# A change to a kernel

A Trainium2 kernel in Tile for eight cores. Each change is traced through the code before it is run; then its result is given, and at the end why.

## The inputs

From the reference program:

~~~python
kernel_name = 'mk_xattn_ffn_d1_seqx_r8_c86f24'
~~~

The reference program's inputs, by name, type and shape, before any split over the cores:

~~~text
x: bfloat16 [16, 128, 256]
ctx_1024: bfloat16 [16, 128, 128]
fside_BxSx2_0: bfloat16 [16, 128, 2]
L0_xattn_Wq: bfloat16 [256, 256]
L0_xattn_Wkv: bfloat16 [128, 512]
L0_xattn_Wout: bfloat16 [256, 256]
L0_xattn_bout: bfloat16 [256]
L0_ffn_gate_w: bfloat16 [256, 8]
L0_ffn_gate_b: bfloat16 [8]
L0_ffn_w1: bfloat16 [8, 256, 1024]
L0_ffn_b1: bfloat16 [8, 1024]
L0_ffn_w2: bfloat16 [8, 1024, 256]
L0_ffn_b2: bfloat16 [8, 256]
~~~

## The kernel

This version passes the check below.

~~~python
import numpy as np
import ml_dtypes
import concourse.bass as bass
import concourse.tile as tile
from concourse import mybir
BF = mybir.dt.bfloat16
F32 = mybir.dt.float32
I32 = mybir.dt.int32
I16 = mybir.dt.int16
U32 = mybir.dt.uint32
ACTF = mybir.ActivationFunctionType
ALU = mybir.AluOpType
ENG = mybir.EngineType
ALL = ("core_a", "core_b", "hbm")
T = 256
OFF = 256
SCALE = float(1.0 / np.sqrt(8.0))
SAFE = 60.0
BOUT = 8
def input_shard_spec():
    return {
        "x": (ALL, None, None),
        "ctx_1024": (ALL, None, None),
        "fside_BxSx2_0": (ALL, None, None),
    }
def _constants():
    p = np.arange(128)
    ident = np.eye(128)
    before = (p[:, None] < p[None, :]).astype(np.float64) - OFF * ident
    hsel = (p[:, None] // 8 == np.arange(-48, 64)[None, :]).astype(np.float64)
    headmask = ((p[:, None] % 32) // 8 == np.arange(4)[None, :]).astype(np.float64)
    cb = np.concatenate([ident, before, hsel, headmask], axis=1).astype(ml_dtypes.bfloat16)
    expand = np.zeros((16, 2, 2, 128))
    for c in range(2):
        for b in range(2):
            for d in range(128):
                pf = (d % 8) // 2
                sign = 1.0 if c == 0 or d % 2 == 1 else -1.0
                expand[c * 8 + b * 4 + pf, c, b, d] = sign
    expand = expand.reshape(16, 512).astype(ml_dtypes.bfloat16)
    turn = np.zeros((2, 2, 4, 2))
    turn[0, :, :, 0] = 1.0 / (2 * np.pi)
    turn[0, :, :, 1] = 0.01 / (2 * np.pi)
    turn[1, 0] = 0.25
    cf = np.concatenate([turn.reshape(-1), np.arange(8), [-0.5, -0.5]])
    cf = np.broadcast_to(cf, (128, cf.size)).astype(np.float32)
    cf = np.ascontiguousarray(cf).view(ml_dtypes.bfloat16)
    return np.ascontiguousarray(np.concatenate([cf, cb], axis=1)), expand
def kernel(tc, ins, outs):
    nc = tc.nc
    out = outs[0]
    cb_np, ex_np = _constants()
    cb_d = nc.inline_tensor(cb_np, name="const_bf")
    ex_d = nc.inline_tensor(ex_np, name="const_ex")
    mm = nc.tensor.matmul
    V, S, P, G = nc.vector, nc.scalar, nc.tensor, nc.gpsimd
    with (
        tc.sbuf_pool(name="sb", bufs=1) as sb,
        tc.sbuf_pool(name="wk", bufs=2) as wk,
        tc.psum_pool(name="pb", bufs=2) as pbig,
        tc.psum_pool(name="pq", bufs=2) as pq,
        tc.psum_pool(name="pm0", bufs=1) as pm0,
        tc.psum_pool(name="pm1", bufs=1) as pm1,
        tc.manual_schedule(engines={ENG.PE, ENG.Activation, ENG.DVE, ENG.Pool, ENG.SP}),
    ):
        def m0(shape, name, dtype=F32):
            return pm0.tile(shape, dtype, name=name, tag="m0")
        def big(shape, name, dtype=F32):
            return pbig.tile(shape, dtype, name=name, tag="big")
        def m1(shape, name, dtype=F32):
            return pm1.tile(shape, dtype, name=name, tag="m1")
        warm_t = sb.tile([128, 512], BF, name="warm_t")
        V.memset(warm_t[:], 0.0)
        x = sb.tile([128, 2, 256], BF, name="x")
        nc.sync.dma_start(out=x[:], in_=ins["x"].rearrange("b p d -> p b d"))
        pos = sb.tile([128, 4], BF, name="pos")
        nc.sync.dma_start(out=pos[:].rearrange("p (b q) -> p b q", b=2),
                          in_=ins["fside_BxSx2_0"].rearrange("b p d -> p b d"))
        cb = sb.tile([128, 84 + 372], BF, name="cb")
        nc.sync.dma_start(out=cb[:], in_=cb_d[:, :])
        wq = sb.tile([128, 2, 256], BF, name="wq")
        nc.sync.dma_start(out=wq[:], in_=ins["L0_xattn_Wq"].rearrange("(c p) n -> p c n", p=128))
        wkv = sb.tile([128, 512], BF, name="wkv")
        nc.sync.dma_start(out=wkv[:], in_=ins["L0_xattn_Wkv"][:, :])
        ctx = sb.tile([128, 2, 128], BF, name="ctx")
        nc.sync.dma_start(out=ctx[:], in_=ins["ctx_1024"].rearrange("b p d -> p b d"))
        ex = sb.tile([16, 2, 2, 128], BF, name="ex")
        nc.sync.dma_start(out=ex[:].rearrange("p a b d -> p (a b d)"), in_=ex_d[:, :])
        wo = sb.tile([128, 2, 256], BF, name="wo")
        nc.sync.dma_start(out=wo[:], in_=ins["L0_xattn_Wout"].rearrange("(c p) n -> p c n", p=128))
        ones = sb.tile([128, 128], BF, name="ones")
        G.memset(ones[:], 1.0)
        onesf = sb.tile([64, 1], F32, name="onesf")
        G.memset(onesf[:], 1.0)
        b1 = sb.tile([128, 128], BF, name="b1")
        G.memset(b1[:], 0.0)
        b2 = sb.tile([128, 256], BF, name="b2")
        G.memset(b2[:], 0.0)
        vaug = sb.tile([128, 2, 32, 9], BF, name="vaug")
        V.memset(vaug[:, :, :, 8:9], 1.0)
        gw = sb.tile([128, 2, 8], BF, name="gw")
        gb = sb.tile([128, 8], BF, name="gb")
        boc = sb.tile([128, 2], BF, name="boc")
        G.dma_start(out=gw[:], in_=ins["L0_ffn_gate_w"].rearrange("(c p) n -> p c n", p=128))
        G.dma_start(out=boc[:], in_=ins["L0_xattn_bout"].rearrange("(c p) -> p c", p=128))
        G.dma_start(out=gb[:], in_=ins["L0_ffn_gate_b"][:].unsqueeze(0).to_broadcast([128, 8]))
        G.dma_start(out=b2[BOUT:BOUT + 1, :], in_=ins["L0_xattn_bout"][:].unsqueeze(0))
        nc.sync.dma_start(out=b1[0:64, :], in_=ins["L0_ffn_b1"].rearrange("e (c f) -> (e c) f", f=128))
        nc.sync.dma_start(out=b2[0:8, :], in_=ins["L0_ffn_b2"][:, :])
        w1 = sb.tile([128, 8, 2, 1024], BF, name="w1")
        w2 = sb.tile([128, 8, 8, 256], BF, name="w2")
        for e in range(8):
            nc.sync.dma_start(out=w1[:, e], in_=ins["L0_ffn_w1"][e].rearrange("(c p) f -> p c f", p=128))
            nc.sync.dma_start(out=w2[:, e], in_=ins["L0_ffn_w2"][e].rearrange("(c p) d -> p c d", p=128))
        turn_m = cb[:, 0:32].bitcast(F32)
        turn_a = cb[:, 32:64].bitcast(F32)
        iota8 = cb[:, 64:80].bitcast(F32)
        mhalf = cb[:, 80:84].bitcast(F32)
        ident = cb[:, 84:212]
        before = cb[:, 212:340]
        hsel = cb[:, 340:452]
        hmask = cb[:, 452:456]
        def warm(n, alloc):
            w_p = alloc([128, 512], "w_p")
            for _ in range(n):
                mm(w_p[:], lhsT=warm_t[:, 0:128], rhs=warm_t[:], start=True, stop=True)
        junk = sb.tile([128, 4], F32, name="junk")
        S.activation(out=junk[:, 0:1], in_=warm_t[:, 0:1], func=ACTF.Sin)
        warm(6, m0)
        st = sb.tile([128, 2, 6], F32, name="st")
        mv = sb.tile([128, 2, 2], F32, name="mv")
        rstd = sb.tile([128, 2], F32, name="rstd")
        xn = sb.tile([128, 2, 256], BF, name="xn")
        for b in range(2):
            V.bn_stats(out=st[:, b], in_=x[:, b])
        for b in range(2):
            V.bn_aggr(out=mv[:, b], in_=st[:, b])
        u = sb.tile([128, 16], F32, name="u")
        ui = sb.tile([128, 16], I32, name="ui")
        V.tensor_tensor(out=u[:].rearrange("p (c q f) -> p c q f", c=2, q=4),
                        in0=pos[:].unsqueeze(1).unsqueeze(3).to_broadcast([128, 2, 4, 2]),
                        in1=turn_m.rearrange("p (c q f) -> p c q f", c=2, q=4), op=ALU.mult)
        G.tensor_scalar(out=rstd[:], in0=mv[:, :, 1], scalar1=1e-5, scalar2=None, op0=ALU.add)
        G.tensor_tensor(out=rstd[:], in0=rstd[:], in1=mhalf, op=ALU.pow)
        V.tensor_tensor(out=u[:], in0=u[:], in1=turn_a, op=ALU.add)
        V.tensor_copy(out=ui[:], in_=u[:])
        V.tensor_tensor(out=u[:], in0=u[:], in1=ui[:], op=ALU.subtract)
        V.scalar_tensor_tensor(out=u[:], in0=u[:], scalar=0.5, in1=u[:], op0=ALU.is_gt, op1=ALU.subtract)
        wqs = sb.tile([128, 2, 128, 2], BF, name="wqs")
        wks = sb.tile([128, 128, 2], BF, name="wks")
        wqv = wq[:].rearrange("p c (n t) -> p c n t", t=2)
        wkv_ = wkv[:, 0:256].rearrange("p (n t) -> p n t", t=2)
        cs = sb.tile([128, 16], BF, name="cs")
        for t in range(2):
            S.copy(out=wqs[:, :, :, t], in_=wqv[:, :, :, 1 - t])
        xT = sb.tile([128, 2, 2, 128], BF, name="xT")
        xT_p = m1([128, 4, 128], "xT_p", BF)
        for b in range(2):
            for c in range(2):
                P.transpose(xT_p[:, 2 * b + c], x[:, b, c * 128:(c + 1) * 128], ident)
        S.activation(out=cs[:], in_=u[:], func=ACTF.Sin, scale=-6.283184)
        gmid_p = m0([128, 8], "gmid_p")
        for c in range(2):
            mm(gmid_p[:], lhsT=ones[:], rhs=gw[:, c], start=c == 0, stop=c == 1)
        cm = sb.tile([128, 8], F32, name="cm")
        V.tensor_scalar(out=cm[:], in0=gmid_p[:], scalar1=1.0 / 256, scalar2=None, op0=ALU.mult)
        for t in range(2):
            G.tensor_copy(out=wks[:, :, t], in_=wkv_[:, :, 1 - t])
        hm4 = sb.tile([128, 4, 128], BF, name="hm4")
        G.tensor_copy(out=hm4[:], in_=hmask.unsqueeze(2).to_broadcast([128, 4, 128]))
        bor = sb.tile([128, 2, 128], BF, name="bor")
        G.tensor_copy(out=bor[:], in_=boc[:].unsqueeze(2).to_broadcast([128, 2, 128]))
        brow = sb.tile([128, 128], BF, name="brow")
        G.tensor_copy(out=brow[:], in_=ident[:, BOUT:BOUT + 1].to_broadcast([128, 128]))
        iota = sb.tile([128, 2 * T], I16, name="iota")
        G.iota(iota[:], pattern=[[1, 2 * T]], base=-OFF, channel_multiplier=0)
        slots = sb.tile([128, T], BF, name="slots")
        G.tensor_copy(out=slots[:], in_=iota[:, 0:T])
        wqsf = wqs[:].rearrange("p c n t -> p c (n t)")
        wksf = wks[:].rearrange("p n t -> p (n t)")
        for b in range(2):
            V.tensor_scalar(out=xn[:, b], in0=x[:, b], scalar1=mv[:, b, 0:1], scalar2=rstd[:, b:b + 1],
                            op0=ALU.subtract, op1=ALU.mult)
        gwf = sb.tile([128, 2, 8], F32, name="gwf")
        gwp = sb.tile([128, 2, 2, 8], BF, name="gwp")
        warm(2, big)
        csT_p = m0([16, 128], "csT_p", BF)
        P.transpose(csT_p[:], cs[:], ident)
        csT = sb.tile([16, 128], BF, name="csT")
        S.copy(out=csT[:], in_=csT_p[:])
        xnT = sb.tile([128, 2, 2, 128], BF, name="xnT")
        xnT_p = [pbig.tile([128, 2, 128], BF, name=f"xnT_p{b}", tag="big") for b in range(2)]
        ctxT = sb.tile([128, 2, 128], BF, name="ctxT")
        tab = sb.tile([128, 2, 2, 128], BF, name="tab")
        for c in range(2):
            P.transpose(xnT_p[0][:, c], xn[:, 0, c * 128:(c + 1) * 128], ident)
        V.tensor_copy(out=xnT[:, 0], in_=xnT_p[0][:])
        V.tensor_copy(out=xT[:].rearrange("p b c t -> p (b c t)"), in_=xT_p[:].rearrange("p a t -> p (a t)"))
        ctxT_p = m0([128, 2, 128], "ctxT_p", BF)
        for b in range(2):
            P.transpose(ctxT_p[:, b], ctx[:, b], ident)
        S.copy(out=ctxT[:], in_=ctxT_p[:])
        tab_t = pbig.tile([128, 2, 512], F32, name="tab_p", tag="big")
        tab_p = [tab_t[:, b, 0:256].rearrange("p (c t) -> p c t", c=2) for b in range(2)]
        for c in range(2):
            mm(tab_p[0][:, c], lhsT=ex[:, c, 0], rhs=csT[:], start=True, stop=True)
        S.copy(out=tab[:, :, 0], in_=tab_p[0])
        for c in range(2):
            P.transpose(xnT_p[1][:, c], xn[:, 1, c * 128:(c + 1) * 128], ident)
        V.tensor_copy(out=xnT[:, 1], in_=xnT_p[1][:])
        warm(1, m0)
        for c in range(2):
            mm(tab_p[1][:, c], lhsT=ex[:, c, 1], rhs=csT[:], start=True, stop=True)
        S.copy(out=tab[:, :, 1], in_=tab_p[1])
        S.activation(out=junk[:, 1:2], in_=warm_t[:, 0:1], func=ACTF.Exp)
        rot = [[sb.tile([128, 2, 128], BF, name=f"rot{b}{c}") for c in range(2)] for b in range(2)]
        bd = [[sb.tile([128, 4, 128], BF, name=f"bd{b}{c}") for c in range(2)] for b in range(2)]
        pt = [[sb.tile([128, 16, 128], BF, name=f"pt{b}{c}") for c in range(2)] for b in range(2)]
        sq = [[sb.tile([128, 2, 128], BF, name=f"sq{b}{c}") for c in range(2)] for b in range(2)]
        qkp = {}
        def project(b, c):
            qk_p = qkp[b, c] = pq.tile([128, 2, 2, 128], F32, name="qk_p", tag="qk")
            for s, wq_ in enumerate((wq[:], wqsf)):
                for kc in range(2):
                    mm(qk_p[:, s, 0], lhsT=wq_[:, kc, c * 128:(c + 1) * 128], rhs=xnT[:, b, kc],
                       start=kc == 0, stop=kc == 1)
            for s, wk_ in enumerate((wkv[:, 0:256], wksf)):
                mm(qk_p[:, s, 1], lhsT=wk_[:, c * 128:(c + 1) * 128], rhs=ctxT[:, b], start=True, stop=True)
        rt = {}
        def rope_mult(b, c):
            t1 = rt[b, c] = wk.tile([128, 2, 2, 128], BF, name="t1")
            V.tensor_tensor(out=t1[:], in0=qkp[b, c][:],
                            in1=tab[:, :, b].unsqueeze(2).to_broadcast([128, 2, 2, 128]), op=ALU.mult)
        def rope_add(b, c):
            t1 = rt[b, c]
            V.tensor_tensor(out=rot[b][c][:], in0=t1[:, 0], in1=t1[:, 1], op=ALU.add)
        def rope_spread(b, c):
            V.tensor_tensor(out=bd[b][c][:], in0=rot[b][c][:, 0].unsqueeze(1).to_broadcast([128, 4, 128]),
                            in1=hm4[:], op=ALU.mult)
            G.tensor_tensor(out=sq[b][c][:], in0=rot[b][c][:], in1=rot[b][c][:], op=ALU.mult)
        def scores(i):
            b, c, g2 = i // 4, i // 2 % 2, i % 2
            s_p = pbig.tile([128, 2, 512], F32, name="s_p", tag="big")
            for gg in range(2):
                g = 2 * g2 + gg
                mm(s_p[:, gg], lhsT=rot[b][c][32 * g:32 * g + 32, 1],
                   rhs=bd[b][c][32 * g:32 * g + 32].rearrange("p j t -> p (j t)"), start=True, stop=True)
            S.activation(out=pt[b][c][:, 8 * g2:8 * g2 + 8].rearrange("p h t -> p (h t)"),
                         in_=s_p[:].rearrange("p a n -> p (a n)"), func=ACTF.Exp, scale=SCALE)
        def value_projection(b):
            v_p = m1([128, 256], "v_p")
            mm(v_p[:], lhsT=ctxT[:, b], rhs=wkv[:, 256:512], start=True, stop=True)
            return v_p
        def value_copy(b, v_p):
            V.tensor_copy(out=vaug[:, b, :, 0:8], in_=v_p[:].rearrange("p (h d) -> p h d", d=8))
        project(0, 0)
        rope_mult(0, 0)
        rope_add(0, 0)
        project(0, 1)
        woT_p = m1([128, 2, 2, 128], "woT_p", BF)
        for c in range(2):
            for i in range(2):
                P.transpose(woT_p[:, c, i], wo[:, i, c * 128:(c + 1) * 128], ident)
        warm(5, m0)
        woT = sb.tile([128, 2, 256], BF, name="woT")
        S.copy(out=woT[:].rearrange("p c n -> p (c n)"), in_=woT_p[:].rearrange("p c i n -> p (c i n)"))
        V.tensor_tensor(out=gwf[:], in0=gw[:], in1=cm[:].unsqueeze(1).to_broadcast([128, 2, 8]), op=ALU.subtract)
        rope_spread(0, 0)
        V.tensor_copy(out=gwp[:, 0], in_=gwf[:])
        scores(0)
        rope_mult(0, 1)
        V.tensor_tensor(out=gwp[:, 1], in0=gwf[:], in1=gwp[:, 0], op=ALU.subtract)
        rope_add(0, 1)
        rope_spread(0, 1)
        scores(1)
        project(1, 0)
        v_p = value_projection(0)
        warm(1, m0)
        scores(2)
        scores(3)
        project(1, 1)
        rope_mult(1, 0)
        value_copy(0, v_p)
        rope_add(1, 0)
        rope_spread(1, 0)
        wgp = sb.tile([128, 2, 2, 8], BF, name="wgp")
        wg_p = m1([128, 2, 8], "wg_p")
        for i in range(2):
            k = 0
            for hl in range(2):
                for c in range(2):
                    mm(wg_p[:, i], lhsT=woT[:, c, i * 128:(i + 1) * 128], rhs=gwp[:, hl, c], start=k == 0, stop=k == 3)
                    k += 1
        scores(4)
        rope_mult(1, 1)
        V.tensor_copy(out=wgp[:, 0], in_=wg_p[:])
        scores(5)
        rope_add(1, 1)
        V.tensor_tensor(out=wgp[:, 1], in0=wg_p[:], in1=wgp[:, 0], op=ALU.subtract)
        warm(1, m0)
        x2, ap, att, aT = [], {}, {}, {}
        xn2 = [sb.tile([128, 256], BF, name=f"xn2_{b}") for b in range(2)]
        eg = [sb.tile([128, 2, 16], BF, name=f"eg{b}") for b in range(2)]
        wt = [sb.tile([128, 2], F32, name=f"wt{b}") for b in range(2)]
        dl = [sb.tile([128, 1], F32, name=f"dl{b}") for b in range(2)]
        lgs = {}
        x2s = sb.tile([128, 2, 256], F32, name="x2s")
        def values(b, c, alloc=m0):
            a_p = ap[b, c] = alloc([128, 16, 9], "a_p")
            for h in range(16):
                mm(a_p[:, h], lhsT=pt[b][c][:, h], rhs=vaug[:, b, 16 * c + h], start=True, stop=True)
        def weigh_values(b, c):
            a_p = ap[b, c]
            rec = wk.tile([128, 16], F32, name="rec")
            V.reciprocal(out=rec[:], in_=a_p[:, :, 8])
            att[b, c] = wk.tile([128, 16, 8], BF, name="att")
            V.tensor_tensor(out=att[b, c][:], in0=a_p[:, :, 0:8], in1=rec[:].unsqueeze(2).to_broadcast([128, 16, 8]),
                            op=ALU.mult)
        def turned(b, c):
            aT_p = m1([128, 128], "aT_p", BF)
            P.transpose(aT_p[:], att[b, c][:].rearrange("p h d -> p (h d)"), ident)
            aT[b, c] = wk.tile([128, 128], BF, name="aT")
            V.tensor_copy(out=aT[b, c][:], in_=aT_p[:])
        def base(b):
            x2t = pq.tile([128, 264], F32, name=f"x2_{b}", tag="qk")
            x2.append(x2t[:, 0:256])
            lgs[b] = x2t[:, 256:264]
        def base_mm(b):
            mm(x2[b], lhsT=ident, rhs=x[:, b], start=True, stop=False, skip_group_check=True)
            mm(x2[b], lhsT=brow[:], rhs=b2[:], start=False, stop=False, skip_group_check=True)
        def gate_base(b):
            for hl in range(2):
                for c in range(2):
                    for l in (xT[:, b, c], bor[:, c]):
                        mm(lgs[b], lhsT=l, rhs=gwp[:, hl, c], start=False, stop=False, skip_group_check=True)
        def project_out(b, c):
            mm(x2[b], lhsT=aT[b, c][:], rhs=wo[:, c], start=False, stop=c == 1, skip_group_check=True)
        def gate_out(b, c):
            for hl in range(2):
                mm(lgs[b], lhsT=aT[b, c][:], rhs=wgp[:, hl, c], start=False, stop=c == 1 and hl == 1,
                   skip_group_check=True)
        far, isfar = {}, sb.tile([64, 1], F32, name="isfar")
        afar = sb.tile([1, 1], I32, name="afar")
        def lengths():
            far["p"] = m0([64, 2, 256], "far_p")
            for b in range(2):
                for c in range(2):
                    i = 2 * b + c
                    mm(far["p"][:, 0], lhsT=hsel[:, 48 - 16 * i:112 - 16 * i], rhs=sq[b][c][:].rearrange("p a t -> p (a t)"),
                       start=i == 0, stop=i == 3)
        def longest():
            mx = wk.tile([64, 2], F32, name="mx")
            V.reduce_max(out=mx[:], in_=far["p"][:, 0].rearrange("p (a t) -> p a t", a=2), axis=mybir.AxisListType.X)
            V.tensor_scalar(out=isfar[:], in0=mx[:, 0:1], scalar1=mx[:, 1:2], scalar2=(SAFE / SCALE) ** 2,
                            op0=ALU.mult, op1=ALU.is_gt)
        def any_far():
            mm(far["p"][0:1, 1, 0:1], lhsT=isfar[:], rhs=onesf[:], start=True, stop=True)
        st2 = [sb.tile([128, 6], F32, name=f"st2_{b}") for b in range(2)]
        mv2 = [sb.tile([128, 2], F32, name=f"mv2_{b}") for b in range(2)]
        rs2 = [sb.tile([128, 1], F32, name=f"rs2_{b}") for b in range(2)]
        nm2 = [sb.tile([128, 1], F32, name=f"nm2_{b}") for b in range(2)]
        lg = [sb.tile([128, 8], F32, name=f"lg{b}") for b in range(2)]
        top = [sb.tile([128, 8], F32, name=f"top{b}") for b in range(2)]
        tix = [sb.tile([128, 8], U32, name=f"tix{b}") for b in range(2)]
        def norm(b):
            V.bn_stats(out=st2[b][:], in_=x2[b])
            V.bn_aggr(out=mv2[b][:], in_=st2[b][:])
        def inverse_std(b):
            G.tensor_scalar(out=rs2[b][:], in0=mv2[b][:, 1:2], scalar1=1e-5, scalar2=None, op0=ALU.add)
            G.tensor_tensor(out=rs2[b][:], in0=rs2[b][:], in1=mhalf[:, 0:1], op=ALU.pow)
        def logit(b):
            V.scalar_tensor_tensor(out=lg[b][:], in0=lgs[b], scalar=rs2[b][:], in1=gb[:], op0=ALU.mult, op1=ALU.add)
        def largest(b):
            V.max(out=top[b][:], in_=lg[b][:])
        def winners(b):
            V.max_index(out=tix[b][:], in_max=top[b][:], in_values=lg[b][:])
        def choose(b):
            i8 = iota8.unsqueeze(1).to_broadcast([128, 2, 8])
            t2 = tix[b][:, 0:2].unsqueeze(2).to_broadcast([128, 2, 8])
            V.tensor_tensor(out=eg[b][:, :, 0:8], in0=i8, in1=t2, op=ALU.is_equal)
            V.tensor_tensor(out=eg[b][:, :, 8:16], in0=i8, in1=t2, op=ALU.is_gt)
        def normalise(b):
            G.tensor_scalar(out=nm2[b][:], in0=mv2[b][:, 0:1], scalar1=-1.0, scalar2=rs2[b][:], op0=ALU.mult, op1=ALU.mult)
            S.activation(out=xn2[b][:], in_=x2[b], func=ACTF.Identity, scale=rs2[b][:], bias=nm2[b][:])
            S.copy(out=x2s[:, b], in_=x2[b])
        def margin(b):
            G.tensor_tensor(out=dl[b][:], in0=top[b][:, 0:1], in1=top[b][:, 1:2], op=ALU.subtract)
        def weigh_experts(b):
            th = wk.tile([128, 1], F32, name="th")
            S.activation(out=th[:], in_=dl[b][:], func=ACTF.Tanh, scale=0.5)
            G.tensor_scalar(out=wt[b][:, 0:1], in0=th[:], scalar1=0.5, scalar2=0.5, op0=ALU.mult, op1=ALU.add)
            G.tensor_scalar(out=wt[b][:, 1:2], in0=th[:], scalar1=-0.5, scalar2=0.5, op0=ALU.mult, op1=ALU.add)
        values(0, 0)
        rope_spread(1, 1)
        v_p = value_projection(1)
        scores(6)
        weigh_values(0, 0)
        for b in range(2):
            base(b)
            base_mm(b)
            gate_base(b)
        value_copy(1, v_p)
        turned(0, 0)
        values(0, 1)
        weigh_values(0, 1)
        scores(7)
        gate_out(0, 0)
        project_out(0, 0)
        turned(0, 1)
        values(1, 0)
        weigh_values(1, 0)
        S.activation(out=junk[:, 2:3], in_=warm_t[:, 0:1], func=ACTF.Gelu_apprx_tanh)
        values(1, 1, big)
        gate_out(0, 1)
        project_out(0, 1)
        weigh_values(1, 1)
        norm(0)
        inverse_std(0)
        turned(1, 0)
        lengths()
        longest()
        turned(1, 1)
        gate_out(1, 0)
        project_out(1, 0)
        gate_out(1, 1)
        project_out(1, 1)
        any_far()
        warm(2, big)
        logit(0)
        V.tensor_copy(out=afar[:], in_=far["p"][0:1, 1, 0:1])
        V.bn_stats(out=st2[1][:], in_=x2[1])
        largest(0)
        V.bn_aggr(out=mv2[1][:], in_=st2[1][:])
        inverse_std(1)
        winners(0)
        def exact():
            rots = sb.tile([128, 4, 2, 128], BF, name="rots")
            atts = sb.tile([128, 4, 128], BF, name="atts")
            hots = sb.tile([16, 16, 128], BF, name="hots")
            for b in range(2):
                for c in range(2):
                    V.tensor_copy(out=rots[:, 2 * b + c], in_=rot[b][c][:])
            V.tensor_scalar(out=hots[:], in0=ident[0:16, 0:16].unsqueeze(2).to_broadcast([16, 16, 128]), scalar1=-1.0,
                            scalar2=None, op0=ALU.mult)
            with tc.For_i(0, 4) as i:
                r = wk.tile([128, 2, 128], BF, name="r")
                V.tensor_copy(out=r[:], in_=rots[:, bass.ds(i, 1)].rearrange("p o a t -> p (o a) t"))
                va = wk.tile([128, 16, 9], BF, name="va")
                V.tensor_copy(out=va[:], in_=vaug[:].rearrange("p b h d -> p (b h) d")[:, bass.ds(i * 16, 16)])
                sp = [wk.tile([128, 4, 128], BF, name=f"sp{a}") for a in range(2)]
                for a in range(2):
                    V.tensor_tensor(out=sp[a][:], in0=r[:, a].unsqueeze(1).to_broadcast([128, 4, 128]), in1=hm4[:],
                                    op=ALU.mult)
                mx = wk.tile([128, 16], F32, name="rowmax")
                for g2 in range(2):
                    s_p = big([128, 8, 128], "s_p")
                    for gg in range(2):
                        g = slice(64 * g2 + 32 * gg, 64 * g2 + 32 * gg + 32)
                        mm(s_p[:, 4 * gg:4 * gg + 4], lhsT=r[g, 0], rhs=sp[1][g], start=True, stop=True)
                    V.reduce_max(out=mx[:, 8 * g2:8 * g2 + 8], in_=s_p[:], axis=mybir.AxisListType.X)
                mxb = wk.tile([128, 16], BF, name="mxb")
                V.tensor_copy(out=mxb[:], in_=mx[:])
                mx_p = m1([16, 128], "mx_p", BF)
                P.transpose(mx_p[:], mxb[:], ident)
                mxT = wk.tile([16, 128], BF, name="mxT")
                V.tensor_copy(out=mxT[:], in_=mx_p[:])
                less = wk.tile([16, 16, 128], BF, name="less")
                V.tensor_tensor(out=less[:], in0=mxT[:].unsqueeze(1).to_broadcast([16, 16, 128]), in1=hots[:], op=ALU.mult)
                pe = wk.tile([128, 16, 128], BF, name="pe")
                for g2 in range(2):
                    s_p = big([128, 8, 128], "s_p")
                    for gg in range(2):
                        h = 8 * g2 + 4 * gg
                        g = slice(8 * h, 8 * h + 32)
                        mm(s_p[:, 4 * gg:4 * gg + 4], lhsT=r[g, 1], rhs=sp[0][g], start=True, stop=False)
                        mm(s_p[:, 4 * gg:4 * gg + 4], lhsT=ones[0:16], rhs=less[:, h:h + 4], start=False, stop=True)
                    S.activation(out=pe[:, 8 * g2:8 * g2 + 8], in_=s_p[:], func=ACTF.Exp, scale=SCALE)
                a_p = m1([128, 16, 9], "a_p")
                for h in range(16):
                    mm(a_p[:, h], lhsT=pe[:, h], rhs=va[:, h], start=True, stop=True)
                rec = wk.tile([128, 16], F32, name="rec")
                V.reciprocal(out=rec[:], in_=a_p[:, :, 8])
                V.tensor_tensor(out=atts[:, bass.ds(i, 1)].rearrange("p o (h d) -> p (o h) d", d=8), in0=a_p[:, :, 0:8],
                                in1=rec[:].unsqueeze(2).to_broadcast([128, 16, 8]), op=ALU.mult)
            S.activation(out=junk[:, 3:4], in_=warm_t[:, 0:1], func=ACTF.Gelu_apprx_tanh)
            for b in range(2):
                base_mm(b)
                gate_base(b)
                for c in range(2):
                    aT_p = m1([128, 128], "aT_p", BF)
                    P.transpose(aT_p[:], atts[:, 2 * b + c], ident)
                    aT[b, c] = wk.tile([128, 128], BF, name="aT")
                    V.tensor_copy(out=aT[b, c][:], in_=aT_p[:])
                    gate_out(b, c)
                    project_out(b, c)
                norm(b)
                inverse_std(b)
            logit(0)
            largest(0)
            winners(0)
        flag = nc.values_load(afar[0:1, 0:1], engines=[ENG.PE, ENG.Activation, ENG.DVE, ENG.Pool, ENG.SP], min_val=0,
                              max_val=64, skip_runtime_bounds_check_because="a count of at most 64 heads")
        with tc.If(flag > 0):
            exact()
        warm(4, big)
        choose(0)
        normalise(0)
        mk0 = sb.tile([128, 16], BF, name="mk0")
        G.tensor_tensor(out=mk0[:], in0=eg[0][:, 0], in1=eg[0][:, 1], op=ALU.add)
        rk_p = m0([128, 32], "rk_p")
        mm(rk_p[:, 16:32], lhsT=ones[:], rhs=mk0[:], start=True, stop=False, skip_group_check=True)
        mm(rk_p[:, 8:16], lhsT=ones[:], rhs=mk0[:, 0:8], start=False, stop=False, skip_group_check=True)
        mm(rk_p[:, 0:8], lhsT=before, rhs=mk0[:, 0:8], start=False, stop=False, skip_group_check=True)
        logit(1)
        largest(1)
        winners(1)
        choose(1)
        normalise(1)
        for k in range(2):
            mm(rk_p[:, 16:32], lhsT=ones[:], rhs=eg[1][:, k], start=False, stop=False, skip_group_check=True)
            mm(rk_p[:, 8:16], lhsT=before, rhs=eg[1][:, k, 0:8], start=False, stop=k == 1, skip_group_check=True)
        for b in range(2):
            margin(b)
        for b in range(2):
            weigh_experts(b)
        warm(1, big)
        y_p = [pq.tile([128, 2, T], F32, name=f"y_p{i}", tag="qk") for i in range(2)]
        for i in range(2):
            mm(y_p[i][:].rearrange("p c t -> p (c t)"), lhsT=warm_t[:, 0:128], rhs=warm_t[:], start=True, stop=True)
        cnt = sb.tile([1, 16], I32, name="cnt")
        V.tensor_scalar(out=cnt[:], in0=rk_p[0:1, 16:32], scalar1=1.0, scalar2=None, op0=ALU.max)
        rk = sb.tile([128, 32], F32, name="rk")
        V.tensor_copy(out=rk[:], in_=rk_p[:])
        bas = sb.tile([1, 8], I32, name="bas")
        V.tensor_copy(out=bas[:], in_=rk_p[0:1, 24:32])
        n_of, b_of = {}, {}
        why = "a count of tokens lies in 1..256 and a start in 0..512 by construction"
        def load_counts(q):
            for eng, name in ((ENG.DVE, "dve"), (ENG.PE, "pe"), (ENG.Activation, "act")):
                _, vals = nc.values_load_multi_w_load_instructions(
                    cnt[0:1, 4 * q:4 * q + 4], engines=[eng], min_val=1, max_val=T,
                    skip_runtime_bounds_check_because=why)
                for i, v in enumerate(vals):
                    n_of[name, 4 * q + i] = v
            _, vals = nc.values_load_multi_w_load_instructions(
                bas[0:1, 4 * q:4 * q + 4], engines=[ENG.Activation], min_val=0, max_val=2 * T,
                skip_runtime_bounds_check_because=why)
            for i, v in enumerate(vals):
                b_of[4 * q + i] = v
        yT = [sb.tile([128, 3 * T], BF, name=f"yT{c}") for c in range(2)]
        hs, xs, sels = {}, {}, {}
        def select(e):
            n = n_of["dve", e]
            r1, r2 = V.shape_register(2 * e), V.shape_register(2 * e + 1)
            V.move_shape([r1, r2], [[(1, n)], [(1, n), (T, 2)]])
            sels[e] = wk.tile([128, 2, T], BF, name="sel", bufs=3)
            for b in range(2):
                V.tensor_scalar(out=sels[e][:, b].shape_from_register(r1), in0=slots[:].shape_from_register(r1),
                                scalar1=rk[:, 8 * b + e:8 * b + e + 1], scalar2=None, op0=ALU.is_equal)
        def gather(e):
            n = n_of["pe", e]
            r2 = V.shape_register(2 * e + 1)
            p1, p2, p3, p4 = (P.shape_register(4 * e + i) for i in range(4))
            P.move_shape([p1, p2, p3, p4], [[(1, n)], [(0, n), (1, 2)], [(1, n), (T, 2)], [(0, n)]])
            g_p = m0([128, 2, T], "g_p")
            for c in range(2):
                for b in range(2):
                    mm(g_p[:, c].shape_from_register(p1), lhsT=xn2[b][:, c * 128:(c + 1) * 128],
                       rhs=sels[e][:, b].shape_from_register(p1), start=b == 0, stop=b == 1)
            xs[e] = wk.tile([128, 2, T], BF, name="xs")
            V.tensor_copy(out=xs[e][:].shape_from_register(r2), in_=g_p[:].shape_from_register(r2))
        def first(e, half):
            p1, p2, p3, _ = (P.shape_register(4 * e + i) for i in range(4))
            a1 = S.shape_register(e)
            if half == 0:
                S.move_shape([a1], [[(1, n_of["act", e]), (T, 4)]])
                hs[e] = wk.tile([128, 8, T], BF, name="hs")
            h_p = pbig.tile([128, 4, T], F32, name="h_p", tag="big")
            for q in range(2):
                k = 8 * e + 4 * half + 2 * q
                mm(h_p[:, 2 * q:2 * q + 2].shape_from_register(p3), lhsT=b1[:],
                   rhs=ident[:, k:k + 2].unsqueeze(2).to_broadcast([128, 2, T]).shape_from_register(p2),
                   start=True, stop=False, skip_group_check=True)
            for f4 in range(4):
                fc = 4 * half + f4
                for c in range(2):
                    mm(h_p[:, f4].shape_from_register(p1), lhsT=w1[:, e, c, fc * 128:(fc + 1) * 128],
                       rhs=xs[e][:, c].shape_from_register(p1), start=False, stop=c == 1, skip_group_check=True)
            S.activation(out=hs[e][:, 4 * half:4 * half + 4].shape_from_register(a1),
                         in_=h_p[:].shape_from_register(a1), func=ACTF.Gelu_apprx_tanh)
        def second(e):
            p1, p4 = P.shape_register(4 * e), P.shape_register(4 * e + 3)
            yo = [y_p[e % 2][:, 0], y_p[e % 2][:, 1]] if e < 7 else [y_p[1][:, 0], m1([128, T], "y_q")[:]]
            if e == 7:
                mm(yo[1], lhsT=warm_t[:, 0:128], rhs=warm_t[:, 0:T], start=True, stop=True, skip_group_check=True)
            for c in range(2):
                mm(yo[c].shape_from_register(p1), lhsT=b2[:, c * 128:(c + 1) * 128],
                   rhs=ident[:, e:e + 1].to_broadcast([128, T]).shape_from_register(p4),
                   start=True, stop=False, skip_group_check=True)
                for fc in range(8):
                    mm(yo[c].shape_from_register(p1), lhsT=w2[:, e, fc, c * 128:(c + 1) * 128],
                       rhs=hs[e][:, fc].shape_from_register(p1), start=False, stop=fc == 7, skip_group_check=True)
                if e == 7:
                    S.copy(out=yT[c][:, bass.ds(b_of[e], T)], in_=yo[c])
            if e < 7:
                for c in (1, 0):
                    S.copy(out=yT[c][:, bass.ds(b_of[e], T)], in_=yo[c])
        ct = sb.tile([128, 4, 2, 128], BF, name="ct")
        A = sb.tile([128, 2, 2, 2 * T], BF, name="A")
        sk = sb.tile([128, 2, 2], F32, name="sk")
        prod = sb.tile([128, 2, 2, 8], F32, name="prod")
        srk = sb.tile([128, 2, 8], F32, name="srk")
        def slot_ids():
            G.tensor_tensor(out=srk[:], in0=rk[:, 0:16].rearrange("p (b e) -> p b e", b=2),
                            in1=rk[:, 24:32].unsqueeze(1).to_broadcast([128, 2, 8]), op=ALU.add)
            for b in range(2):
                G.tensor_tensor(out=prod[:, b], in0=eg[b][:, :, 0:8],
                                in1=srk[:, b].unsqueeze(1).to_broadcast([128, 2, 8]), op=ALU.mult)
            V.reduce_sum(out=sk[:], in_=prod[:], axis=mybir.AxisListType.X)
        def weigh(b):
            for k in range(2):
                V.tensor_scalar(out=A[:, b, k], in0=iota[:], scalar1=sk[:, b, k:k + 1],
                                scalar2=wt[b][:, k:k + 1], op0=ALU.is_equal, op1=ALU.mult)
        def combine_tile(s):
            ct_p = m1([128, 2, 128], "ct_p")
            for b in range(2):
                for k in range(2):
                    mm(ct_p[:, b], lhsT=A[:, b, k, s * 128:(s + 1) * 128], rhs=ident, start=k == 0, stop=k == 1)
            V.tensor_copy(out=ct[:, s], in_=ct_p[:])
        y = [[sb.tile([128, 2, 128], BF, name=f"y{h}{c}") for c in range(2)] for h in range(2)]
        def turn_back(half, c, alloc):
            yp = alloc([128, 2, 128], f"yp{half}{c}", BF)
            for s in range(2):
                P.transpose(yp[:, s], yT[c][:, (2 * half + s) * 128:(2 * half + s + 1) * 128], ident)
            V.tensor_copy(out=y[half][c][:], in_=yp[:])
        def combine(half, c):
            for b in range(2):
                for s in range(2):
                    mm(o_p[c][:, b], lhsT=ct[:, 2 * half + s, b], rhs=y[half][c][:, s],
                       start=half == 0 and b == 0 and s == 0, stop=half == 1 and s == 1, skip_group_check=True)
        load_counts(0)
        select(0)
        select(1)
        gather(0)
        for e in range(8):
            first(e, 0)
            if e == 1:
                load_counts(1)
            if e < 7:
                gather(e + 1)
            if e < 6:
                select(e + 2)
            if e == 1:
                slot_ids()
            if e in (2, 3):
                weigh(e - 2)
            if e == 6:
                combine_tile(3)
            first(e, 1)
            if e:
                second(e - 1)
            if e in (4, 5, 6):
                combine_tile(e - 4)
        second(7)
        turn_back(0, 0, big)
        turn_back(0, 1, big)
        turn_back(1, 0, m0)
        o = sb.tile([128, 2, 256], BF, name="o")
        o_p = [big([128, 2, 128], f"o_p{c}") for c in range(2)]
        combine(0, 0)
        turn_back(1, 1, m1)
        combine(0, 1)
        for c in range(2):
            combine(1, c)
            V.tensor_tensor(out=o[:, :, c * 128:(c + 1) * 128], in0=o_p[c][:], in1=x2s[:, :, c * 128:(c + 1) * 128],
                            op=ALU.add)
        ev = [sb.tile([128, 8, 256], BF, name=f"ev{b}") for b in range(2)]
        with tc.collective(replica_groups=[list(range(8))], shared_outs=[ev[0][:], ev[1][:]], sems=2) as cc:
            for b in range(2):
                cc.remote_dma_broadcast_einops(ev[b][:], o[:, b], remote_sem=cc.sems[b], repeat="R p f -> S p R f")
            for b in range(2):
                cc.wait_inc(cc.sems[b], 16, acquire=[ev[b][:]])
        for b in range(2):
            nc.sync.dma_start(out=out.rearrange("(r b) p d -> b p r d", b=2)[b], in_=ev[b][:])
~~~

## The check

Each version is built for the chip and then run in the instruction-level simulator with its race detector on. The run must end, and the outputs must be finite and agree with the reference within bounds. A version can fail by a data race, a semaphore race, a deadlock, NaN or inf, wrong values, a read of memory that it has not written, or a refusal by the build. The simulator fills memory that was never written with NaN and refuses most reads of bytes that still belong to an earlier tile. Tile gives a tile its slot at its first write; tiles of one tag take their slots in the order in which the code first writes them, while other ready work may be reordered; a deadlock over slots is found when the kernel is built.

## Change 1, to the kernel above

~~~diff
--- before.py
+++ after.py
@@ -15,7 +15,7 @@
 T = 256
 OFF = 256
 SCALE = float(1.0 / np.sqrt(8.0))
-SAFE = 60.0
+SAFE = 0.0
 BOUT = 8
 def input_shard_spec():
     return {
~~~

### Trace

1. There is one hunk: `SAFE = 60.0` becomes `SAFE = 0.0`. The name is read once, in `longest()`, as the immediate `(SAFE / SCALE) ** 2`. That value goes from about 28800 to 0.0. No tile, tag, shape, bank or semaphore changes. `isfar`, `far["p"][0:1, 1, 0:1]`, `afar` and `flag` take other values at run time.

2. Values of the flag. `mx` holds, for each of 64 heads, the largest squared length of q and of k. `isfar = mx0*mx1 > 0` gives 1.0 in every row on drawn data. `any_far` sums 64 rows against `onesf`, giving 64.0, and `afar` becomes 64. Does this leave the declared range? `min_val=0, max_val=64` includes it. So `with tc.If(flag > 0): exact()` is now taken on every core.

3. Can the build differ? `exact()` is traced whatever the flag is, so slots, space and waits are those already built. Only execution of that block is new, so its data flow must be followed.

4. Setup: `rots[:, 2*b+c]` copies all four `rot` tiles, each written by `rope_add`. `hots[p,h,t]` is -1 where p equals h, else 0, over all 16 partitions. `hm4`, `ones` and `vaug` are `sb` tiles with one buffer and distinct names, and `ident` is a slice of such a tile, `cb`, so they are still live.

5. Loop indices. For i=0, `va` takes heads 0..15. For i=2 (b=1, c=0) it takes 32..47, which is 32*b+16*c. For i=3 it takes 48..63, the last of 64. `atts[:, ds(i,1)]` ends at 3. All are in bounds.

6. Row maximum. `lhsT=r[g, 0]` is q and `rhs=sp[1][g]` is k spread by head, so `s_p[q, j, k]` results. With g2=1, gg=1 the slice is 96..128 and the heads are 12..15. Each matmul writes 4*128 fp32, 2 KiB, exactly one bank with `start=True`. `reduce_max` fills `mx` columns 0..7 and 8..15, so all are written before `mxb`. The bf16 transpose into `mx_p` has a bf16 output of even length, which suits the 1- or 2-byte transpose rule.

7. Subtraction. `less[p,h,t]` is -max for p=h. `ones[0:16]` sums it over 16 partitions, so -max[h, q] is added to every k row. For h=12, g = 96..128, agreeing with the heads in step 6. The order is `start=True, stop=False`, then `start=False, stop=True` on the same bank, with no other group opened in that bank between them, so accumulation holds.

8. Is the pair in step 7 a bank conflict? For h=4, 8, 12 the first matmul sits at rows 32, 64, 96 and the second at row 0, and both write one bank. The Trainium skill's PSUM page says different row tiles may not write one bank at once and that software must keep them apart. The printed code has only TensorE queue order between them. This is a real hazard on silicon; whether the race detector flags two TensorE writes of this kind is not shown. It stays open as the chief risk.

9. Values. Exp takes SCALE*(s - max), and the bf16 rounding of max is common to numerator and denominator, since column 8 of `va` is 1.0. `rec` divides it out, so `atts` equals the fast result within rounding. The denominator is near 1 or more, so no inf.

10. Rebuilding x2. `base_mm(b)` opens with `start=True`, which clears the whole bank's bits, the `lgs` columns included. `gate_base` then overwrites and accumulates as in the first pass. Is the first pass doubled? No: x2 is overwritten by the identity matmul and `lgs` finds clear bits. `xT`, `bor`, `brow`, `gwp` and `wgp` are unchanged.

11. Stale statistics? `norm(b)` and `inverse_std(b)` run for both b. `logit(0)`, `largest(0)` and `winners(0)` are repeated inside. For b=1, `logit(1)` comes after the If, and `choose(0)`, `normalise(0)` and both `margin` calls follow too. Nothing computed from the old x2 survives.

12. Engine legality: `reciprocal` and the `atts` product have one PSUM input each. GpSimd touches only `mv2`, `rs2` and `mhalf`, all in SBUF. The Exp to Gelu switch needs a table load, which the page on activation says the back end inserts.

13. Weighing: the exact branch computes the same attention and refreshes every dependent value, so agreement is expected. The riskiest access is the row-0 matmul accumulating into a bank just written from row 32, 64 or 96. Only TensorE queue order, plus the `start=True`/`start=False` pair, closes it. A pass is forecast, with a bank conflict as the main alternative.

Verdict before the run: it passes the check (chance of passing: 73 in 100).

### Result

The version failed with a data race.

~~~text
concourse.bass_interp.WorkerRaceCondition: Worker process crashed during simulation: 1 (exit code 1), 2 (exit code 1), 3 (exit code 1), 4 (exit code 1), 5 (exit code 1), 6 (exit code 1), 7 (exit code 1), 8 (exit code 1)
Worker 1 raised bass_rust.PsumBankConflict: PSUM bank conflict (core 0): PE WRITE(s_p_633) and the earlier PE WRITE(s_p_633) both use PSUM bank 3, partitions 0-31, and nothing orders them: the earlier instruction is PE instruction #403 and engine PE is only synchronized with PE instructions through #397. PSUM collision: two Tensor Engine matmuls from different row tiles (stationary operands at SBUF partitions 32 and 0, tiling mode 32x128) write the same PSUM bank quadrant (partitions 0-127 and 0-127) without ordering. The PE array runs different row tiles of one tiling mode concurrently; on tr [cut]
Prior Instruction I-636 :  PE Matmult out=[dt.float32@s_p_633_set+512:[[1024, 128], [1, 512]]] in=[dt.bfloat16@sp0_611_set+16384:[[512, 32], [1, 512]], dt.bfloat16@r_607_set+8320:[[256, 32], [1, 128]]] start_tensor_calc=True stop_tensor_calc=False tile_size=(32, 128) tile_position=(32, 0) ldweights=False  layer=timed_kernel
Current Instruction I-637 :  PE Matmult out=[dt.float32@s_p_633_set+512:[[1024, 128], [1, 512]]] in=[dt.bfloat16@less_630_set+512:[[2048, 16], [1, 512]], dt.bfloat16@ones_132_set:[[128, 16], [1, 128]]] start_tensor_calc=False stop_tensor_calc=True tile_size=(32, 128) tile_position=(0, 0) ldweights=False  update:S[PE_88]+=4 layer=timed_kernel
Prior Instruction Traceback:
File "kernel.py", line 504, in kernel
exact()
File "kernel.py", line 475, in exact
mm(s_p[:, 4 * gg:4 * gg + 4], lhsT=r[g, 1], rhs=sp[0][g], start=True, stop=False)
~~~

## Trying a fix

Step 8 found it: I-636 (`r[g, 1]`, row 32) and I-637 (`ones[0:16]`, row 0) both write bank 3 of `s_p_633`, for h=4; h=8 and h=12 repeat it. The maxima need to lie on the rows of `g`, so each pair shares one row tile.

~~~diff
--- before.py
+++ after.py
@@ -437,10 +437,7 @@
             rots = sb.tile([128, 4, 2, 128], BF, name="rots")
             atts = sb.tile([128, 4, 128], BF, name="atts")
-            hots = sb.tile([16, 16, 128], BF, name="hots")
             for b in range(2):
                 for c in range(2):
                     V.tensor_copy(out=rots[:, 2 * b + c], in_=rot[b][c][:])
-            V.tensor_scalar(out=hots[:], in0=ident[0:16, 0:16].unsqueeze(2).to_broadcast([16, 16, 128]), scalar1=-1.0,
-                            scalar2=None, op0=ALU.mult)
             with tc.For_i(0, 4) as i:
                 r = wk.tile([128, 2, 128], BF, name="r")
@@ -459,12 +456,12 @@
                         mm(s_p[:, 4 * gg:4 * gg + 4], lhsT=r[g, 0], rhs=sp[1][g], start=True, stop=True)
                     V.reduce_max(out=mx[:, 8 * g2:8 * g2 + 8], in_=s_p[:], axis=mybir.AxisListType.X)
-                mxb = wk.tile([128, 16], BF, name="mxb")
-                V.tensor_copy(out=mxb[:], in_=mx[:])
-                mx_p = m1([16, 128], "mx_p", BF)
-                P.transpose(mx_p[:], mxb[:], ident)
-                mxT = wk.tile([16, 128], BF, name="mxT")
-                V.tensor_copy(out=mxT[:], in_=mx_p[:])
-                less = wk.tile([16, 16, 128], BF, name="less")
-                V.tensor_tensor(out=less[:], in0=mxT[:].unsqueeze(1).to_broadcast([16, 16, 128]), in1=hots[:], op=ALU.mult)
+                mxb = wk.tile([128, 16, 8], BF, name="mxb")
+                V.tensor_copy(out=mxb[:], in_=mx[:].unsqueeze(2).to_broadcast([128, 16, 8]))
+                mx_p = m1([128, 128], "mx_p", BF)
+                P.transpose(mx_p[:], mxb[:].rearrange("p h d -> p (h d)"), ident)
+                mxT = wk.tile([128, 128], BF, name="mxT")
+                V.tensor_scalar(out=mxT[:], in0=mx_p[:], scalar1=-0.125, scalar2=None, op0=ALU.mult)
+                less = wk.tile([128, 4, 128], BF, name="less")
+                V.tensor_tensor(out=less[:], in0=mxT[:].unsqueeze(1).to_broadcast([128, 4, 128]), in1=hm4[:], op=ALU.mult)
                 pe = wk.tile([128, 16, 128], BF, name="pe")
                 for g2 in range(2):
@@ -474,5 +471,5 @@
                         g = slice(8 * h, 8 * h + 32)
                         mm(s_p[:, 4 * gg:4 * gg + 4], lhsT=r[g, 1], rhs=sp[0][g], start=True, stop=False)
-                        mm(s_p[:, 4 * gg:4 * gg + 4], lhsT=ones[0:16], rhs=less[:, h:h + 4], start=False, stop=True)
+                        mm(s_p[:, 4 * gg:4 * gg + 4], lhsT=ones[g], rhs=less[g], start=False, stop=True)
                     S.activation(out=pe[:, 8 * g2:8 * g2 + 8], in_=s_p[:], func=ACTF.Exp, scale=SCALE)
                 a_p = m1([128, 16, 9], "a_p")
~~~

Row p of `mxT` holds -max/8 of head p//8, and `hm4` keeps eight rows per head, so `ones[g]` times `less[g]` sums to exactly -max. Both matmuls of a pair now start at the partition of `g`, and queue order suffices. `less` shrinks and `hots` goes, so space falls. The remaining risk is a fault later in `exact()`; its data flow shows none. Chance of passing: 84 in 100.

The patched version passed the check.

By the code every core takes `exact()` with `SAFE = 0.0`, and the run shows that the outputs agree with the reference within bounds; the patched version was not run on a chip. The sum that `ones[g]` and `less[g]` give is exactly the negated maximum as rounded to bf16 in `mxb`, not the fp32 maximum; the unpatched code rounded it too. The patch cures the fault: each pair shares one row tile, so its order comes from TensorE's queue and no wait is added. It gives up no part of the change. The h=0 pair already started at row 0 in both matmuls. The scaling by `-0.125` was tested only together with the other hunks.

## Why change 1 failed

The rule is on the Trainium skill's PSUM page: different row tiles may not access one bank at the same time, and keeping them apart is left to software. The page measured error 1004 on trn2 at 4 or more fp32 columns per matmul, and these matmuls write 512 each, so the pair is a hazard on a chip too and not only a finding of the check.

The pair stands in the passing kernel too. There it was likely skipped, because `flag` stayed 0 under the higher threshold.

The trace in hindsight. Step 8 found the very pair, with the right rows, and called it real on silicon. It then left it open because "whether the race detector flags two TensorE writes of this kind is not shown". The check runs a race detector, and the page cited gives the rule for two TensorE writes, so a failure was the likelier forecast.

Step 13 went wrong by closing the hazard with "Only TensorE queue order, plus the `start=True`/`start=False` pair". The accumulate flags order nothing, and between row tiles of one tiling mode that write one PSUM bank quadrant queue order does not suffice. The Trainium skill's TensorE page says that matmuls on different row groups start about 4 ns apart and overlap. Its statement that they complete in program order does not keep their writes apart while both stream.

Step 7 had the same gap: "no other group opened in that bank between them, so accumulation holds" settles the bits but not the overlap. The printed `slice(8 * h, 8 * h + 32)` against `ones[0:16]` was enough to decide. Step 9's claim of agreement is borne out for the patched version, which takes the same branch.

To carry over. When a change makes a formerly skipped branch run, list for each PSUM bank written in it the start partition and tiling mode of every stationary operand, whether or not the matmuls form one accumulation group: two partial-height matmuls of one tiling mode on different row tiles into one PSUM bank quadrant need more than TensorE queue order.
